# A change to a kernel

A Trainium2 kernel in raw Bass. Each change is traced through the code before it is run; then its result is given, and at the end why.

## The inputs

From the reference program:

~~~python
kernel_name = 'mk_adaln_d1_jaxref_r8_4f4051'
~~~

The reference program's inputs, by name, type and shape:

~~~text
L0_attn_x: float32 [4, 256, 256]
L0_attn_Wq: float32 [256, 256]
L0_attn_bq: float32 [256]
L0_attn_Wk: float32 [256, 256]
L0_attn_bk: float32 [256]
L0_attn_Wv: float32 [256, 256]
L0_attn_bv: float32 [256]
L0_attn_Wo: float32 [256, 256]
L0_attn_bo: float32 [256]
L0_ffn_w_router: float32 [8, 256]
L0_ffn_wg: float32 [8, 640, 256]
L0_ffn_wu: float32 [8, 640, 256]
L0_ffn_wd: float32 [8, 256, 640]
L0_ffn_sg: float32 [2, 640, 256]
L0_ffn_su: float32 [2, 640, 256]
L0_ffn_sd: float32 [2, 256, 640]
L0_c: float32 [4, 256]
L0_wmod: float32 [256, 1536]
~~~

## The kernel

This version passes the check below. Parts that the changes do not touch are left out, as marked.

~~~python
import concourse.bass as bass
from concourse import mybir
from contextlib import ExitStack
B, N, C = 4, 256, 256
H, D = 16, 16
P = 128
T = B * N
NT = T // P
TB = N // P
KC = C // P
GH = 4
G = H // GH
E, NSH, I = 8, 2, 640
IT = I // P
TC = 512
NCH = T // TC
# ... lines 17 to 19 left out
SA, CA, GA, SB, CB, GB = range(6)
WC = 2 * KC * P + C
TOPK = 2
SW = 2 * P
STEPS = TOPK * T // SW + E - 1
# ... lines 25 to 28 left out
VS = (H - 1) * HD + P
# ... lines 30 to 32 left out
def adaln_block_kernel(nc, x, c_t, wmod, wqk, bqk, low_rows, wv, bv, wo, bo, wr, experts, shared, out):
# ... lines 34 to 40 left out
    ds = bass.ds
# ... lines 42 to 44 left out
    with ctx:
        def sb(name, shape, dt=fp32, where=ctx):
            return where.enter_context(nc.sbuf_tensor(name, shape, dt))
        def sem(name):
            return ctx.enter_context(nc.semaphore(name))
        ident = sb("ident", [P, P])
        x_sb = sb("x_sb", [P, NT, C])
        gb_b = sb("gb_b", [P, B, C])
# ... lines 53 to 56 left out
        half = sb("half", [P, TB])
        cand = sb("cand", [P, NT, E])
        thr = sb("thr", [P, E, T // SW])
        before = sb("before", [P, E, E])
        step_no = sb("step_no", [1, STEPS, E])
        upper = sb("upper", [P, P], bf16)
        ones = sb("ones", [P, P], bf16)
        wr_hi = sb("wr_hi", [P, KC, P], f32r)
        wr_lo = sb("wr_lo", [P, KC, P], f32r)
# ... lines 66 to 98 left out
        h_hi = sb("h_hi", [P, KC, T], f32r)
        h_lo = sb("h_lo", [P, KC, T], f32r)
        a1 = ExitStack()
        bv_b = sb("bv_b", [P, C], where=a1)
        wqk_raw = sb("wqk_raw", [P, G, 2 * KC * P], where=a1)
# ... lines 104 to 106 left out
        zeros = sb("zeros", [P, C], where=a1)
        wqk_hi = sb("wqk_hi", [P, 2 * KC * P], f32r, where=a1)
        wqk_lo = sb("wqk_lo", [P, 2 * KC * P], f32r, where=a1)
# ... lines 110 to 114 left out
        a0 = ExitStack()
        mod_sb = sb("mod_sb", [P, 2, KC, B], where=a0)
        wmod_sb = sb("wmod_sb", [P, KC, 6 * C], where=a0)
        ct_sb = sb("ct_sb", [P, KC, B], where=a0)
        sc_sb = sb("sc_sb", [P, KC, B], where=a0)
        wr_sb = sb("wr_sb", [P, KC, P], where=a0)
        wv_raw = sb("wv_raw", [P, KC, C], where=a0)
        wv_hi = sb("wv_hi", [P, KC, C], f32r, where=a0)
        wv_lo = sb("wv_lo", [P, KC, C], f32r, where=a0)
# ... lines 124 to 131 stand in the diff
        nmax = sb("nmax", [P, SR, 4], where=a1)
        p_t = sb("p_t", [P, TR, 6 * P], where=a1)
# ... lines 134 to 139 stand in the diff
        ot_hi = sb("ot_hi", [P, 2, TB * C], f32r, where=a7)
        ot_lo = sb("ot_lo", [P, 2, TB * C], f32r, where=a7)
        a7.close()
        xn = sb("xn", [P, NT, C], where=a1)
        ga_b = sb("ga_b", [P, B, C], where=a1)
        sb_b = sb("sb_b", [P, B, C], where=a1)
        cb_b = sb("cb_b", [P, B, C], where=a1)
        wo_hi = sb("wo_hi", [P, KC, C], f32r, where=a1)
        wo_lo = sb("wo_lo", [P, KC, C], f32r, where=a1)
        bo_b = sb("bo_b", [P, C], where=a1)
        v_from = nc.sbuf_bytes_remaining
        v_sb = sb("v_sb", [P, NT, VS], where=a1)
        h_tok = v_sb[:, :, 0:C]
        late_to = nc.sbuf_bytes_remaining
        h_full = sb("h_full", [P, 2, KC, N], where=a1)
        wo_raw = sb("wo_raw", [P, KC, C], where=a1)
        a1.close()
        w_hi = sb("w_hi", [P, IT, WC], f32r)
        w_lo = sb("w_lo", [P, IT, WC], f32r)
        a4 = ExitStack()
        experts_from = nc.sbuf_bytes_remaining
        w_raw = sb("w_raw", [P, E, IT, WC], where=a4)
        w_bytes = 4 * IT * WC
        assert experts_from - late_from >= LATE_FROM * w_bytes and experts_from - late_to <= (E - 1) * w_bytes
        assert experts_from - v_from >= (E - 2) * w_bytes
        a4.close()
        y_in = sb("y_in", [P, NT, TOPK, C])
        mix = sb("mix", [P, NT, C])
# ... lines 168 to 176 stand in the diff
        s_sc = sem("s_sc")
# ... lines 178 to 184 stand in the diff
        s_rstd = sem("s_rstd")
        s_xn = sem("s_xn")
        s_xt = sem("s_xt")
        s_hhi = sem("s_hhi")
        s_hful = sem("s_hful")
        s_hlo = sem("s_hlo")
        s_wvs = sem("s_wvs")
        s_wos = sem("s_wos")
        s_vp = sem("s_vp")
        s_v = sem("s_v")
        s_wqkh = sem("s_wqkh")
        s_wqks = sem("s_wqks")
# ... lines 197 to 203 left out
        s_kd = [sem(f"s_kd{ch}") for ch in range(NCH)]
        s_wrs = sem("s_wrs")
# ... lines 206 to 230 left out
        s_zero = sem("s_zero")
# ... lines 232 to 262 left out
        s_yst = sem("s_yst")
# ... lines 264 to 269 left out
        s_c3 = sem("s_c3")
        s_res = sem("s_res")
        s_out = sem("s_out")
        UE = NCH * IT
# ... lines 274 to 279 stand in the diff
        def load_shared(sp, j):
            sp.dma_start(w_raw[:, SHARED_AT[j], :, :], shared[j].rearrange("p (i w) -> p i w", w=WC)).then_inc(s_ws[j], 16)
        def step_of(dram, k):
# ... lines 283 to 306 stand in the diff
            sp.wait_ge(s_h2l, B)
            sp.wait_ge(s_h2h, B)
            sp.wait_ge(s_htok, NT)
            load_shared(sp, 1)
# ... lines 311 to 318 left out
            sp.dma_start(xg[:, :, :], step_of(slots_x, 0)).then_inc(s_xg, 16)
            sp.wait_ge(s_gt, 1)
            sp.dma_start(xg[:, :, :], step_of(slots_x, 1)).then_inc(s_xg, 16)
            def store_step(k):
                sp.wait_ge(s_yo, k + 3)
                sp.sem_inc(s_own, 1)
                sp.dma_start(step_of(slots_y, k), y_out[:, :, :]).then_inc(s_yst, 16)
            with sp.Fori(0, STEPS - 2) as k:
                sp.wait_ge(s_gt, k + 2)
                sp.sem_inc(s_own, 1)
                sp.dma_start(xg[:, :, :], step_of(slots_x, k + 2)).then_inc(s_xg, 16)
                store_step(k)
            for k in range(STEPS - 2, STEPS):
                store_step(k)
            for n in range(NT):
                sp.wait_ge(s_res, n + 1)
                sp.dma_start(out_tiles[:, n, :], x_sb[:, n, :]).then_inc(s_out, 16)
            sp.wait_ge(s_out, 16 * NT)
        def inverse_deviation(pool, k):
# ... lines 338 to 369 stand in the diff
                      allow_small_or_imprecise_dtypes=True).then_inc(s_const, 1)
            pool.iota(step_no[:, :, :], pattern=[[1, STEPS], [0, E]], base=0, channel_multiplier=0,
                      allow_small_or_imprecise_dtypes=True).then_inc(s_const, 1)
            pool.memset(before[:, :, :], 1.0).then_inc(s_pstep, 1)
            pool.memset(upper[:, :], 1.0).then_inc(s_pstep, 1)
            pool.wait_ge(s_pstep, 6 + B)
            pool.affine_select(out=before[:, :, :], in_=before[:, :, :], compare_op=ALU.is_ge, fill=0.0,
# ... lines 377 to 384 stand in the diff
            pool.wait_ge(s_xn, NT)
            for b in range(B):
                pool.tensor_tensor(x_sb[:, TB * b:TB * b + TB, :], x_sb[:, TB * b:TB * b + TB, :],
                                   y_gated.rearrange("p a t c -> p (a t) c")[:, b:b + 1, :].to_broadcast([P, TB, C]),
                                   ALU.add).then_inc(s_xb, 1)
            for b in range(B):
                inverse_deviation(pool, B + b)
            for i in range(IT):
# ... lines 393 to 399 stand in the diff
                for j in range(TOPK):
                    pool.indirect_dma_start(slots_x[:, :], bass.IndirectOffsetOnAxis(ap=slot_i[j][:, n:n + 1], axis=0),
                                            h_tok[:, n, :], None).then_inc(s_scat, 16)
            pool.wait_ge(s_sh, 2)
            for n in range(NT):
                pool.tensor_tensor(y_shared[:, n, :], y_shared[:, n, :], gb_b[:, n // TB, :], ALU.mult).then_inc(s_shg, 1)
            for n in range(NT):
                pool.wait_ge(s_shg, n + 1)
                pool.tensor_tensor(x_sb[:, n, :], x_sb[:, n, :], y_shared[:, n, :], ALU.add).then_inc(s_x3, 1)
            pool.wait_ge(s_yst, 16 * (STEPS + 1))
# ... lines 410 to 421 left out
        def ln_norm(dve, k):
            dve.wait_ge(s_rstd, k + 1)
            for t in range(TB):
                n = TB * (k % B) + t
                dve.tensor_scalar(xn[:, n, :], x_sb[:, n, :], mv[:, n, 0:1], rstd[:, n:n + 1],
                                  ALU.subtract, ALU.mult).then_inc(s_xn, 1)
        def ln_transpose(pe, k):
            pe.wait_ge(s_xn, TB * (k + 1))
            if k >= 2:
                pe.wait_ge(s_hful, KC * (k - 1))
            for c in range(KC):
                for t in range(TB):
                    last = pe.transpose(ps[:, 6 + k % 2, c * N + t * P:c * N + (t + 1) * P],
                                        xn[:, TB * (k % B) + t, c * P:(c + 1) * P], ident[:, :])
            last.then_inc(s_xt, 1)
        def ln_high(act, k):
            b = k % B
            act.wait_ge(s_hful, KC * (k + 1))
            act.activation(h_hi[:, :, b * N:(b + 1) * N], h_full[:, k % 2, :, :], ACT.Copy).then_inc(s_hhi, 1)
        def ln_full(dve, k):
            b = k
            dve.wait_ge(s_xt, k + 1)
            if k >= 2:
                dve.wait_ge(s_hlo, k - 1)
            for c in range(KC):
                dve.tensor_scalar(h_full[:, k % 2, c, :], ps[:, 6 + k % 2, c * N:(c + 1) * N],
                                  mod_sb[:, 1, c, b:b + 1], mod_sb[:, 0, c, b:b + 1],
                                  ALU.mult, ALU.add).then_inc(s_hful, 1)
        def ln_low(dve, k):
            b = k % B
            dve.wait_ge(s_hhi, k + 1)
            dve.tensor_tensor(h_lo[:, :, b * N:(b + 1) * N], h_full[:, k % 2, :, :],
                              h_hi[:, :, b * N:(b + 1) * N].bitcast(fp32), ALU.subtract).then_inc(s_hlo, 1)
        def products(pe, dst, pairs, start=True, stop=True, skip=False):
            for j, (a, m) in enumerate(pairs):
                last = pe.matmul(dst, a, m, start=start and j == 0, stop=stop and j == len(pairs) - 1,
                                 skip_group_check=skip)
            return last
        def three(a_hi, a_lo, m_hi, m_lo):
            return [(a_hi, m_hi), (a_hi, m_lo), (a_lo, m_hi)]
# ... lines 462 to 470 left out
        def project_out(pe, b):
# ... lines 472 to 474 left out
            for t in range(TB):
                pairs = []
# ... lines 477 to 488 left out
        def channels_high(act, b):
            act.wait_ge(s_h2t, b + 1)
            act.activation(h_hi[:, :, b * N:(b + 1) * N], ps[:, b, :].rearrange("p (c n) -> p c n", c=KC),
                           ACT.Copy).then_inc(s_h2h, 1)
        def channels_low(dve, b):
            dve.wait_ge(s_h2h, b + 1)
            dve.tensor_tensor(h_lo[:, :, b * N:(b + 1) * N], ps[:, b, :].rearrange("p (c n) -> p c n", c=KC),
                              h_hi[:, :, b * N:(b + 1) * N].bitcast(fp32), ALU.subtract).then_inc(s_h2l, 1)
# ... lines 497 to 499 left out
            return (e + 1, i) if e >= 0 and i < (IT if e == 0 else 2) else None
        def next_weights(e, eid, i):
            if e == 1:
                return w_raw[:, SHARED_AT[1], i, :]
# ... lines 504 to 514 stand in the diff
                    o = (i * KC + c) * B
# ... lines 516 to 538 stand in the diff
                for k in range(KC):
                    w = slice((m * KC + k) * P, (m * KC + k + 1) * P)
                    pairs += three(wqk_hi[:, w], wqk_lo[:, w], h_hi[:, k, tok], h_lo[:, k, tok])
                products(pe, ps[:, bank, :], pairs).then_inc(done, 1)
            def project_k(g, ch, bank):
                pe.wait_ge(s_wqks, g + 1)
                pe.wait_ge(s_q, g * NCH + ch)
                project(1, g, ch, bank, s_projk)
            def project_q(g, ch, bank):
                pe.wait_ge(s_k, g * NCH + ch + 1)
                project(0, g, ch, bank, s_projq)
            def scores(g, u):
                b, pair = u // 2, u % 2
                if u % (UN // NCH) == 0:
                    ch = u // (UN // NCH)
                    pe.wait_ge(s_q, g * NCH + ch + 1)
# ... lines 555 to 572 left out
            def values(g, u):
# ... lines 574 to 577 left out
                for i in range(2):
                    first = (2 * pair + i) * HD
                    for qt in range(TB):
                        blocks = [(i, 0)] if qt == 0 else [(2 + 2 * i, 0), (3 + 2 * i, 1)]
                        o = (2 * qt + i) * P
                        last = products(pe, ps[:, 6, o:o + P],
                                        [(p_t[:, u % TR, blk * P:(blk + 1) * P],
                                          v_sb[:, TB * b + kt, ds(g * GH * HD + first, P)]) for blk, kt in blocks])
                last.then_inc(s_pv, 1)
            def group(g, last=False):
                for u in range(UN):
# ... lines 589 to 592 left out
                    if not (last and over):
                        transposes(g + over, ahead)
                    values(g, u)
                    if u in PROJ_K and not last:
# ... lines 597 to 622 stand in the diff
                    pe.wait_ge(s_v, B)
            transposes(0, 0)
            with pe.Fori(0, G - 1) as g:
                group(g)
            group(G - 1, last=True)
            pe.wait_ge(s_at, 1 + G * UN)
            pe.wait_ge(s_wos, 2)
# ... lines 630 to 636 left out
            pe.wait_ge(s_wrs, 2)
            for ch in range(NCH):
                pe.wait_ge(s_h2l, (ch + 1) * TC // N)
                tok = slice(ch * TC, (ch + 1) * TC)
                pairs = []
# ... lines 642 to 645 left out
            def gate_up(u):
# ... lines 647 to 651 left out
                tok = slice(ch * TC, (ch + 1) * TC)
                for part in range(2):
                    pairs = []
# ... lines 655 to 706 left out
            def step_gate_up(k, i, odd):
# ... lines 708 to 710 left out
                for part in range(2):
                    pairs = []
# ... lines 713 to 738 left out
            with pe.Fori(0, STEPS // 2) as pair:
                for odd in range(2):
                    k = pair * 2 + odd
                    step_tokens(k + 1, 7)
                    step_products(k, odd)
            step_products(STEPS - 1, 0, last=True)
# ... lines 745 to 771 stand in the diff
                act.activation(wqk_hi[:, :], wqk_raw[:, ds(g, 1), :].rearrange("p a w -> p (a w)"),
                               ACT.Copy).then_inc(s_wqkh, 1)
            def k_high(g, ch, bank, first=False):
                tok = slice(ch * TC, (ch + 1) * TC)
                act.wait_ge(s_projk, g * NCH + ch + 1)
                if not first:
                    act.wait_ge(s_kd[ch], g * GH * 16)
                act.sem_inc(s_own, 1)
                act.activation(k_parts[:, 0, tok], ps[:, bank, :], ACT.Identity, bias=bqk_sb[:, 2, ds(g, 1)]).then_inc(s_khi, 1)
            def q_high(g, ch, bank, first=False):
                tok = slice(ch * TC, (ch + 1) * TC)
                act.wait_ge(s_projq, g * NCH + ch + 1)
                if not first:
                    act.wait_ge(s_q, g * NCH + ch + 1 - NCH)
                act.sem_inc(s_own, 1)
                act.activation(q_sub[:, tok], ps[:, bank, :], ACT.Identity,
                               scale=low_sb[:, 0:1], bias=bqk_sb[:, 1, ds(g, 1)]).then_inc(s_qsub, 1)
# ... lines 789 to 797 left out
            def weights_out(g, u):
                act.wait_ge(s_t, g * UN + u + 1)
                act.activation(p_t[:, u % TR, 0:3 * P], ps[:, 4, 0:3 * P], ACT.Copy).then_inc(s_pta, 1)
            def group(g, last=False):
                for u in range(UN):
# ... lines 803 to 809 left out
                    over, ahead = divmod(u + 2, UN)
                    if not (last and over):
                        exps(g + over, ahead)
# ... lines 813 to 821 stand in the diff
            with act.Fori(0, G - 1) as g:
                group(g)
            group(G - 1, last=True)
            for b in range(B):
# ... lines 826 to 828 left out
                act.activation(ot_hi[:, b % 2, :], ps[:, 4 + b % 2, :], ACT.Copy).then_inc(s_oth, 1)
            def shared_high(i):
                act.activation(w_hi[:, i, :], w_raw[:, SHARED_AT[0], i, :], ACT.Copy).then_inc(s_wh, 1)
# ... lines 832 to 838 left out
            act.activation(lg_t[:, :], ps[0:E, 4:6, :].rearrange("p a w -> p (a w)"), ACT.Copy).then_inc(s_lgt, 1)
            for u in range(NSH * UE):
# ... lines 841 to 847 left out
                if split_tile(u):
# ... lines 849 to 857 left out
                    act.activation(w_hi[:, i, :], next_weights(e, eid, i), ACT.Copy).then_inc(s_wh, 1)
# ... lines 859 to 861 left out
                act.activation(act_hi[:, u % 2, :], act_f[:, u % 2, :], ACT.Copy).then_inc(s_ah, 1)
            def step_tokens_high(k, odd, bank):
                act.wait_ge(s_gt, k + 1)
                act.activation(xt_hi[odd][:, :, :], ps[:, bank, :].rearrange("p (c w) -> p c w", c=KC),
                               ACT.Copy).then_inc(s_xth, 1)
            step_tokens_high(0, 0, 0)
            act.wait_ge(s_dn, NSH * UE)
            act.activation(y_shared[:, 0:NT // 2, :], ps[:, 4:6, :].rearrange("p a (t c) -> p (a t) c", c=C),
                           ACT.Copy).then_inc(s_sh, 1)
            def step_out(k, odd):
                act.wait_ge(s_rdn, (k + 1) * IT)
                act.wait_ge(s_yst, 16 * (k + 1))
                act.activation(y_out[:, :, :], ps[:, 5 + odd, :].rearrange("p (t c) -> p t c", c=C),
                               ACT.Copy).then_inc(s_yo, 1)
            def step_hidden(k, odd, first=False, last=False):
                for i in range(IT):
                    ring = (odd + i) % 2
                    act.wait_ge(s_rgu, k * IT + i + 1)
                    act.activation(r_f[:, ring, :], ps[:, i, 0:SW], ACT.Silu).then_inc(s_rsilu, 1)
                    if i < LEAD or not last:
# ... lines 882 to 884 left out
                        act.activation(w_hi[:, tile, :], next_weights(2, eid, tile), ACT.Copy).then_inc(s_wh, 1)
                    act.wait_ge(s_rau, k * IT + i + 1)
                    act.activation(r_hi[:, i, :], r_f[:, ring, :], ACT.Copy).then_inc(s_rah, 1)
# ... lines 888 to 892 left out
            with act.Fori(0, STEPS // 2 - 1) as pair:
                for odd in (1, 0):
                    step_hidden(pair * 2 + (2 - odd), odd)
            step_hidden(STEPS - 2, 1)
            step_hidden(STEPS - 1, 0, last=True)
            step_out(STEPS - 1, 0)
            for n in range(NT):
                act.wait_ge(s_yin[n], 16 * TOPK)
# ... lines 901 to 951 stand in the diff
                                  wqk_hi[:, :].bitcast(fp32), ALU.subtract).then_inc(s_wqks, 1)
            def k_low(g, ch, bank):
                tok = slice(ch * TC, (ch + 1) * TC)
                dve.wait_ge(s_khi, g * NCH + ch + 1)
                dve.scalar_tensor_tensor(out=k_parts[:, 1, tok], in0=ps[:, bank, :], scalar=bqk_sb[:, 2, ds(g, 1)],
                                         in1=k_parts[:, 0, tok].bitcast(fp32), op0=ALU.add, op1=ALU.subtract).then_inc(s_k, 1)
            def q_strips(g, ch, bank):
                tok = slice(ch * TC, (ch + 1) * TC)
                dve.wait_ge(s_qsub, g * NCH + ch + 1)
                dve.scalar_tensor_tensor(out=q_st[:, tok], in0=ps[:, bank, :], scalar=bqk_sb[:, 0, ds(g, 1)],
                                         in1=q_sub[:, tok].bitcast(fp32), op0=ALU.add, op1=ALU.subtract).then_inc(s_q, 1)
            def masked(g, u):
                pair = u % 2
                dve.wait_ge(s_s, g * UN + u + 1)
                dve.sem_inc(s_own, 1)
# ... lines 967 to 976 left out
                dve.tensor_scalar(nmax[:, u % SR, :], rmax[:, u % SR, :], -SCALE, None, ALU.mult).then_inc(s_nm, 1)
# ... lines 978 to 980 left out
            def normalise(g, u):
# ... lines 982 to 986 left out
                for qt in range(TB):
                    last = dve.tensor_tensor(
                        attn[:, TB * b + qt, ds(g * GH * D + pair * 2 * D, 2 * D)].rearrange("p (h d) -> p h d", d=D),
                        o[:, qt, :, 0:D],
                        rsum[:, u % TR, 2 * qt:2 * qt + 2].unsqueeze(2).to_broadcast([P, 2, D]), ALU.mult)
                last.then_inc(s_at, 1)
            def group(g, last=False):
                for u in range(UN):
# ... lines 995 to 997 left out
                    if not last:
                        if u == 0:
                            group_weights_low(g + 1)
                        if u - 1 in PROJ_K:
                            k_low(g + 1, PROJ_K[u - 1], PROJ_BANK)
                        if u - 1 in PROJ_Q:
                            q_strips(g + 1, PROJ_Q[u - 1], PROJ_BANK)
                    over, ahead = divmod(u + 1, UN)
# ... lines 1006 to 1023 stand in the diff
            group(G - 1, last=True)
            def attention_low(b):
                dve.wait_ge(s_oth, b + 1)
                dve.tensor_tensor(ot_lo[:, b % 2, :], ps[:, 4 + b % 2, :], ot_hi[:, b % 2, :].bitcast(fp32),
                                  ALU.subtract).then_inc(s_otl, 1)
            def gated(b):
# ... lines 1030 to 1032 left out
                dve.tensor_tensor(y_gated[:, b % 2, :, :], ps[:, 6 + b % 2, :].rearrange("p (t c) -> p t c", c=C),
                                  ga_b[:, b:b + 1, :].to_broadcast([P, TB, C]), ALU.mult).then_inc(s_yg, 1)
            def residual(b):
                dve.wait_ge(s_yg, b + 1)
                tiles = slice(TB * b, TB * b + TB)
                dve.tensor_tensor(x_sb[:, tiles, :], x_sb[:, tiles, :], y_gated[:, b % 2, :, :], ALU.add).then_inc(s_x2, 1)
                dve.wait_ge(s_x2, b + 1)
                ln_stats(dve, B + b)
            def modulated(b):
                dve.wait_ge(s_mv, TB * (B + b + 1))
                for t in range(TB):
                    n = TB * b + t
                    dve.scalar_tensor_tensor(out=h_mean[:, b % 2, t, :], in0=x_sb[:, n, :], scalar=mv[:, n, 0:1],
                                             in1=cb_b[:, b, :], op0=ALU.subtract, op1=ALU.mult).then_inc(s_hstep, 1)
                dve.wait_ge(s_rstd, B + b + 1)
                for t in range(TB):
                    n = TB * b + t
                    dve.wait_ge(s_hstep, n + 1)
                    dve.scalar_tensor_tensor(out=h_tok[:, n, :], in0=h_mean[:, b % 2, t, :], scalar=rstd[:, n:n + 1],
                                             in1=sb_b[:, b, :], op0=ALU.mult, op1=ALU.add).then_inc(s_htok, 1)
# ... lines 1053 to 1079 left out
            def second():
# ... lines 1081 to 1083 left out
                dve.tensor_tensor(chosen[:, :, :], rt["m1"][:, :, :], rt["m2"][:, :, :], ALU.add).then_inc(s_rk_in, 1)
# ... lines 1085 to 1089 left out
            def slots():
# ... lines 1091 to 1094 left out
                step(dve.tensor_tensor(ahead[:, :, :], before[:, :, :], blocks[:, :].unsqueeze(1).to_broadcast([P, E, E]),
                                       ALU.mult), R)
                step(dve.tensor_reduce(first_block[:, :], ahead[:, :, :], AX.X, ALU.add), R)
                step(dve.scalar_tensor_tensor(out=rt["slot"][:, :, :], in0=first_block[:, :].unsqueeze(1).to_broadcast([P, NT, E]),
                                              scalar=float(SW), in1=rank[:, 0:NT, :],
                                              op0=ALU.mult, op1=ALU.add), R)
                for j in ("1", "2"):
                    step(dve.tensor_tensor(rt["u" + j][:, :, :], rt["m" + j][:, :, :], rt["slot"][:, :, :], ALU.mult), R)
                    step(dve.tensor_reduce(rv["f" + j][:, :], rt["u" + j][:, :, :], AX.X, ALU.add), R)
                    dve.tensor_copy(slot_i[int(j) - 1][:, :], rv["f" + j][:, :]).then_inc(s_slot, 1)
            def step_experts():
                step(dve.tensor_tensor(end_block[:, :], first_block[:, :], blocks[:, :], ALU.add), R)
                step(dve.tensor_tensor(past[:, :, :], end_block[0:1, :].unsqueeze(1).to_broadcast([1, STEPS, E]),
                                       step_no[:, :, :], ALU.is_le), R)
# ... lines 1109 to 1115 stand in the diff
                    dve.tensor_scalar(rt["z"][:, :, :], ps[:, u % 2, 0:NT * E].rearrange("p (n e) -> p n e", e=E),
                                      -1.0, EXP_MAX, ALU.mult, ALU.min).then_inc(s_rz, 1)
                if u == RK_AT:
                    dve.wait_ge(s_rk, 1)
                    step(dve.tensor_copy(rank[:, :, :], ps[:, u % 2, 0:(NT + 1) * E].rearrange("p (n e) -> p n e", e=E)), s_rkc)
                dve.wait_ge(s_silu, u + 1)
                dve.tensor_tensor(act_f[:, u % 2, :], act_f[:, u % 2, :], ps[:, 2 + u % 2, :], ALU.mult).then_inc(s_au, 1)
                if u >= 1 and split_tile(u - 1):
# ... lines 1124 to 1129 left out
                    dve.tensor_tensor(w_lo[:, i, :], next_weights(e, eid, i), w_hi[:, i, :].bitcast(fp32),
                                      ALU.subtract).then_inc(s_wlo, 1)
                dve.wait_ge(s_ah, u + 1)
                dve.tensor_tensor(act_lo[:, u % 2, :], act_f[:, u % 2, :], act_hi[:, u % 2, :].bitcast(fp32),
                                  ALU.subtract).then_inc(s_al, 1)
# ... lines 1135 to 1146 left out
            def step_tokens_low(k, odd, bank):
                dve.wait_ge(s_xth, k + 1)
                dve.tensor_tensor(xt_lo[odd][:, :, :], ps[:, bank, :].rearrange("p (c w) -> p c w", c=KC),
                                  xt_hi[odd][:, :, :].bitcast(fp32), ALU.subtract).then_inc(s_xtl, 1)
# ... lines 1151 to 1153 left out
            def step_hidden(k, odd, last=False):
                for i in range(IT):
                    ring = (odd + i) % 2
                    dve.wait_ge(s_rsilu, k * IT + i + 1)
                    dve.tensor_tensor(r_f[:, ring, :], r_f[:, ring, :], ps[:, i, SW:2 * SW], ALU.mult).then_inc(s_rau, 1)
                    if i < LEAD or not last:
# ... lines 1160 to 1163 left out
                        dve.tensor_tensor(w_lo[:, tile, :], next_weights(2, eid, tile), w_hi[:, tile, :].bitcast(fp32),
                                          ALU.subtract).then_inc(s_wlo, 1)
# ... lines 1166 to 1183 left out
def kernel(**inputs):
# ... lines 1185 to 1194 left out
    wqk = np.stack([wq, wk], 1).reshape(G, 2, P, KC, P).transpose(4, 0, 1, 3, 2)
# ... lines 1196 to 1223 left out
~~~

## The check

Each version is built for the chip and then run in the instruction-level simulator with its race detector on. The run must end, and the outputs must be finite and agree with the reference within bounds. A version can fail by a data race, a semaphore race, a deadlock, NaN or inf, wrong values, a read of memory that it has not written, or a refusal by the build. The simulator fills memory that was never written with NaN and refuses most reads of bytes that still belong to an earlier tile. The race detector takes semaphore waits and drains, with what follows from them, as order. Queue order serves between TensorE's matmuls and transposes, except in the row-tile case below; on another engine it does not order a compute instruction's write after an earlier compute instruction's read, whatever the distance. It also counts as data races, when nothing orders them, two engines on one PSUM bank and 32-partition quadrant, reads included; two matmuls from different row tiles of one tiling mode into one bank and quadrant; and two Pool instructions in which different Q7 cores both read or both write the same 16 partitions, the cores being counted from each operand's start partition. A wait on an engine's compute instruction covers its earlier compute instructions. Most reads of SBUF or PSUM bytes last written under another tensor's name are refused, padding included.

## Change 1, to the kernel above

~~~diff
--- before.py
+++ after.py
@@ -124,8 +124,6 @@
         rows = sb("rows", [B, 2, C], where=a0)
         gate_abs = sb("gate_abs", [B, 2, C], where=a0)
         gate_sign = sb("gate_sign", [B, 2, C], where=a0)
-        rows_fin = sb("rows_fin", [B, 4, C], where=a0)
-        sel = sb("sel", [B, B, P], where=a0)
         a0.close()
         p_sb = sb("p_sb", [P, SR, 6 * P], where=a1)
         rmax = sb("rmax", [P, SR, 4], where=a1)
@@ -134,6 +132,9 @@
         rsum = sb("rsum", [P, TR, 4], where=a1)
         late_from = nc.sbuf_bytes_remaining
         attn = sb("attn", [P, NT, C], where=a1)
+        a8 = ExitStack()
+        rows_fin = sb("rows_fin", [B, 4, C], where=a8)
+        a8.close()
         h_mean = sb("h_mean", [P, 2, TB, C], where=a1)
         y_gated = sb("y_gated", [P, 2, TB, C], where=a1)
         a7 = ExitStack()
@@ -168,9 +169,13 @@
         ps = ctx.enter_context(nc.psum_tensor("ps", [P, 8, 512], fp32))
         s_xload = [sem(f"s_xload{b}") for b in range(B)]
         s_small = sem("s_small")
-        s_wmod = sem("s_wmod")
+        s_ct = sem("s_ct")
+        s_wmod = [sem(f"s_wmod{j}") for j in range(2)]
+        s_ident = sem("s_ident")
+        s_zeros = sem("s_zeros")
+        s_rows = sem("s_rows")
         s_wvl = sem("s_wvl")
-        s_wqkl = sem("s_wqkl")
+        s_wqkl = [sem(f"s_wqkl{j}") for j in range(2)]
         s_wol = sem("s_wol")
         s_const = sem("s_const")
         s_pstep = sem("s_pstep")
@@ -178,7 +183,6 @@
         s_modp = sem("s_modp")
         s_mod = sem("s_mod")
         s_gstep = sem("s_gstep")
-        s_gbp = sem("s_gbp")
         s_gb = sem("s_gb")
         s_st = sem("s_st")
         s_mv = sem("s_mv")
@@ -274,6 +278,7 @@
         QB = (0, 2 * P)
         slots_x = nc.dram_tensor("slots_x", (STEPS * SW, C), fp32).ap()
         slots_y = nc.dram_tensor("slots_y", (STEPS * SW, C), fp32).ap()
+        rows_dram = nc.dram_tensor("rows_dram", (B, 4, C), fp32).ap()
         block = ctx.enter_context(nc.Block())
         def load_expert(sp, e):
             sp.dma_start(w_raw[:, e, :, :], experts[e].rearrange("p (i w) -> p i w", w=WC)).then_inc(s_we[e], 16)
@@ -283,24 +288,33 @@
             return dram[ds(k * SW, SW), :].rearrange("(t p) c -> p t c", p=P)
         @block.sync
         def _(sp):
-            for b in range(B):
+            def load_x(b):
                 sp.dma_start(x_sb[:, TB * b:TB * b + TB, :], x_tiles[:, TB * b:TB * b + TB, :]).then_inc(s_xload[b], 16)
+            load_x(0)
+            load_x(1)
+            sp.dma_start(wqk_raw[:, 0, :], wqk[:, 0, :]).then_inc(s_wqkl[0], 16)
+            load_x(2)
+            load_x(3)
             sp.dma_start(wv_raw[:, :, :], wv).then_inc(s_wvl, 16)
-            sp.dma_start(wqk_raw[:, :, :], wqk).then_inc(s_wqkl, 16)
+            sp.dma_start(wqk_raw[:, 1:G, :], wqk[:, 1:G, :]).then_inc(s_wqkl[1], 16)
             sp.dma_start(wo_raw[:, :, :], wo).then_inc(s_wol, 16)
-            sp.wait_ge(s_const, 1)
-            sp.dma_start(slots_x.rearrange("(p r) c -> p r c", p=P),
-                         zeros[:, :].unsqueeze(1).to_broadcast([P, STEPS * SW // P, C])).then_inc(s_zero, 16)
-            sp.sem_inc(s_yst, 16)
             sp.wait_ge(s_kdz, 2)
-            with sp.Fori(0, G) as g:
+            def k_to_strips(g):
                 for ch in range(NCH):
                     sp.wait_ge(s_k, g * NCH + ch + 1)
                     for r in range(GH):
                         rows_r, tok = slice(STR * r, STR * r + STR), slice(ch * TC, (ch + 1) * TC)
                         sp.dma_start(kd[rows_r, :, r, tok].bitcast(fp32), k_parts[rows_r, :, tok].bitcast(fp32)).then_inc(s_kd[ch], 16)
+            slots_by_row = slots_x.rearrange("(p r) c -> p r c", p=P)
+            third = STEPS * SW // P // (G - 1)
+            sp.wait_ge(s_zeros, 1)
+            with sp.Fori(0, G - 1) as g:
+                k_to_strips(g)
+                sp.dma_start(slots_by_row[:, ds(g * third, third), :],
+                             zeros[:, :].unsqueeze(1).to_broadcast([P, third, C])).then_inc(s_zero, 16)
+            k_to_strips(G - 1)
             sp.wait_ge(s_at, 1 + G * UN)
-            sp.wait_ge(s_zero, 16)
+            sp.wait_ge(s_zero, 16 * (G - 1))
             load_shared(sp, 0)
             for e in range(LATE_FROM):
                 load_expert(sp, e)
@@ -338,32 +352,34 @@
             t = slice(TB * (k % B), TB * (k % B) + TB)
             pool.wait_ge(s_mv, TB * (k + 1))
             pool.tensor_scalar(var_eps[:, t], mv[:, t, 1], EPS, None, ALU.add).then_inc(s_pstep, 1)
-            pool.wait_ge(s_pstep, 5 + k if k < B else 7 + k)
+            pool.wait_ge(s_pstep, 4 + k if k < B else 7 + k)
             pool.tensor_tensor(rstd[:, t], var_eps[:, t], half[:, :], ALU.pow).then_inc(s_rstd, 1)
         @block.gpsimd
         def _(pool):
-            pool.memset(zeros[:, :], 0.0).then_inc(s_const, 1)
             pool.memset(ident[:, :], 0.0).then_inc(s_pstep, 1)
-            pool.memset(sel[:, :, :], 0.0).then_inc(s_pstep, 1)
             pool.memset(mask[:, :], 0.0).then_inc(s_pstep, 1)
-            pool.memset(v_sb[:, :, :], 0.0).then_inc(s_pstep, 1)
-            pool.memset(half[:, :], -0.5).then_inc(s_const, 1)
-            pool.memset(ones[:, :], 1.0).then_inc(s_const, 1)
-            pool.wait_ge(s_pstep, 4)
+            pool.memset(half[:, :], -0.5).then_inc(s_pstep, 1)
+            pool.memset(zeros[:, :], 0.0).then_inc(s_zeros, 1)
+            pool.wait_ge(s_pstep, 3)
             pool.affine_select(out=ident[:, :], in_=ident[:, :], compare_op=ALU.not_equal, fill=1.0,
-                               base=0, pattern=[[-1, P]], channel_multiplier=1).then_inc(s_const, 1)
-            pool.affine_select(out=sel[:, :, :], in_=sel[:, :, :], compare_op=ALU.not_equal, fill=1.0,
-                               base=0, pattern=[[-1, B], [0, P]], channel_multiplier=1).then_inc(s_const, 1)
+                               base=0, pattern=[[-1, P]], channel_multiplier=1).then_inc(s_ident, 1)
             for blk, sign in ((0, 1), (1, -1), (2, 1)):
                 m = mask[:, blk * P:(blk + 1) * P]
                 pool.affine_select(out=m, in_=m, compare_op=ALU.is_ge, fill=NEG_INF / SCALE,
                                    base=0, pattern=[[-sign, P]], channel_multiplier=sign).then_inc(s_const, 1)
+            for k in range(B):
+                inverse_deviation(pool, k)
             for part in range(2):
                 pool.memset(kd[:, part, :, :].bitcast(fp32), 0.0).then_inc(s_kdz, 1)
+            pool.memset(v_sb[:, :, :], 0.0).then_inc(s_pstep, 1)
+            pool.wait_ge(s_pstep, 4 + B)
             heads = v_sb[:, :, 0:H * HD].rearrange("p n (h d) -> p n h d", d=HD)[:, :, :, D:HD]
             pool.memset(heads, 1.0).then_inc(s_const, 1)
-            for k in range(B):
-                inverse_deviation(pool, k)
+            pool.memset(ones[:, :], 1.0).then_inc(s_const, 1)
+            pool.wait_ge(s_wrs, 1)
+            pool.tensor_tensor(wr_lo[:, :, :], wr_sb[:, :, :], wr_hi[:, :, :].bitcast(fp32), ALU.subtract).then_inc(s_wrs, 1)
+            pool.wait_ge(s_wos, 1)
+            pool.tensor_tensor(wo_lo[:, :, :], wo_raw[:, :, :], wo_hi[:, :, :].bitcast(fp32), ALU.subtract).then_inc(s_wos, 1)
             pool.iota(cand[:, :, :], pattern=[[0, NT], [1, E]], base=-E, channel_multiplier=0,
                       allow_small_or_imprecise_dtypes=True).then_inc(s_const, 1)
             pool.iota(thr[:, :, :], pattern=[[0, E], [SW, T // SW]], base=0, channel_multiplier=0,
@@ -377,8 +393,13 @@
                                base=-1, pattern=[[1, E], [-1, E]], channel_multiplier=0).then_inc(s_const, 1)
             pool.affine_select(out=upper[:, :], in_=upper[:, :], compare_op=ALU.is_ge, fill=0.0,
                                base=-1, pattern=[[1, P]], channel_multiplier=-1).then_inc(s_const, 1)
-            pool.wait_ge(s_gb, 4)
-            pool.wait_ge(s_small, 16 * 6)
+            pool.wait_ge(s_gstep, 7)
+            pool.dma_start(rows_dram, rows_fin[:, :, :]).then_inc(s_rows, 16)
+            pool.wait_ge(s_rows, 16)
+            for i, dst in enumerate((ga_b, gb_b, sb_b, cb_b)):
+                pool.dma_start(dst[:, :, :], rows_dram[:, i, :].partition_broadcast(P)).then_inc(s_gb, 16)
+            pool.wait_ge(s_gb, 16 * 4)
+            pool.wait_ge(s_small, 16 * 5)
             pool.tensor_tensor(y_gated.rearrange("p a t c -> p (a t) c"), ga_b[:, :, :],
                                bo_b[:, :].unsqueeze(1).to_broadcast([P, B, C]), ALU.mult).then_inc(s_xb, 1)
             pool.wait_ge(s_xb, 1)
@@ -393,7 +414,7 @@
                 pool.wait_ge(s_wh, i + 1)
                 pool.tensor_tensor(w_lo[:, i, :], w_raw[:, SHARED_AT[0], i, :], w_hi[:, i, :].bitcast(fp32),
                                    ALU.subtract).then_inc(s_wlo, 1)
-            pool.wait_ge(s_zero, 16)
+            pool.wait_ge(s_zero, 16 * (G - 1))
             pool.wait_ge(s_slot, TOPK)
             pool.wait_ge(s_htok, NT)
             for n in range(NT):
@@ -504,11 +525,11 @@
             return w_raw[:, ds(eid, 1), i, :].rearrange("p a w -> p (a w)")
         PROJ_K, PROJ_Q = {1: 0, 5: 1}, {2: 0, 6: 1}
         PROJ_BANK = 7
-        FIRST_BANKS = ((7, 6), (5, 4))
+        FIRST_BANKS = ((5, 4), (7, 6))
         @block.tensor
         def _(pe):
             pe.wait_ge(s_sc, 1)
-            pe.wait_ge(s_wmod, 16)
+            pe.wait_ge(s_wmod[0], 16)
             for i, m in enumerate((SA, CA)):
                 for c in range(KC):
                     col = m * C + c * P
@@ -516,23 +537,27 @@
                     last = products(pe, ps[:, 0, o:o + B],
                                     [(wmod_sb[:, k, col:col + P], sc_sb[:, k, :]) for k in range(KC)])
             last.then_inc(s_modp, 1)
-            for i, m in enumerate((GA, GB, SB, CB)):
-                last = products(pe, ps[0:B, 1 + 4 * (i // 2), (i % 2) * C:(i % 2 + 1) * C],
-                                [(sc_sb[:, k, :], wmod_sb[:, k, m * C:(m + 1) * C]) for k in range(KC)])
-            last.then_inc(s_modp, 1)
-            pe.wait_ge(s_const, 5)
-            for b in range(2):
+            pe.wait_ge(s_ident, 1)
+            for b in range(B):
                 ln_transpose(pe, b)
-            pe.wait_ge(s_gstep, 7)
-            for i in range(4):
-                if i >= 2:
-                    pe.wait_ge(s_gb, i - 1)
-                for b in range(B):
-                    last = pe.matmul(ps[:, 2 + 2 * (i % 2) + b // 2, (b % 2) * C:(b % 2 + 1) * C], sel[:, b, :],
-                                     rows_fin[:, i, :], start=True, stop=True)
-                last.then_inc(s_gbp, 1)
-                if i < 2:
-                    ln_transpose(pe, 2 + i)
+            def rows_by_batch():
+                pe.wait_ge(s_wmod[1], 16)
+                pe.wait_ge(s_mod, 2)
+                for i, m in enumerate((GA, GB, SB, CB)):
+                    last = products(pe, ps[0:B, i // 2, (i % 2) * C:(i % 2 + 1) * C],
+                                    [(sc_sb[:, k, :], wmod_sb[:, k, m * C:(m + 1) * C]) for k in range(KC)])
+                last.then_inc(s_modp, 1)
+            def value_products(b):
+                pe.wait_ge(s_hlo, b + 1)
+                if b >= 2:
+                    pe.wait_ge(s_v, b - 1)
+                for t in range(TB):
+                    tok = slice((TB * b + t) * P, (TB * b + t + 1) * P)
+                    pairs = []
+                    for k in range(KC):
+                        pairs += three(h_hi[:, k, tok], h_lo[:, k, tok], wv_hi[:, k, :], wv_lo[:, k, :])
+                    last = products(pe, ps[:, 2 + b % 2, t * C:(t + 1) * C], pairs)
+                last.then_inc(s_vp, 1)
             def project(m, g, ch, bank, done):
                 tok = slice(ch * TC, (ch + 1) * TC)
                 pairs = []
@@ -597,26 +622,17 @@
                         project_k(g + 1, PROJ_K[u], PROJ_BANK)
                     if u in PROJ_Q and not last:
                         project_q(g + 1, PROJ_Q[u], PROJ_BANK)
-            pe.wait_ge(s_gb, 4)
             pe.wait_ge(s_wqks, 1)
             for ch in range(NCH):
                 pe.wait_ge(s_hlo, (ch + 1) * TC // N)
                 project(1, 0, ch, FIRST_BANKS[ch][0], s_projk)
                 project(0, 0, ch, FIRST_BANKS[ch][1], s_projq)
-            pe.wait_ge(s_wvs, 2)
-            pe.wait_ge(s_mod, 2)
-            pe.wait_ge(s_gstep, 1)
-            for b in range(B):
-                pe.wait_ge(s_hlo, b + 1)
-                if b >= 2:
-                    pe.wait_ge(s_v, b - 1)
-                for t in range(TB):
-                    tok = slice((TB * b + t) * P, (TB * b + t + 1) * P)
-                    pairs = []
-                    for k in range(KC):
-                        pairs += three(h_hi[:, k, tok], h_lo[:, k, tok], wv_hi[:, k, :], wv_lo[:, k, :])
-                    last = products(pe, ps[:, 2 + b % 2, t * C:(t + 1) * C], pairs)
-                last.then_inc(s_vp, 1)
+                if ch == 0:
+                    pe.wait_ge(s_wvs, 2)
+                for b in range(ch * TC // N, (ch + 1) * TC // N):
+                    value_products(b)
+            rows_by_batch()
+            pe.wait_ge(s_gstep, 3)
             for u in range(3):
                 scores(0, u)
                 if u == 0:
@@ -745,27 +761,23 @@
         @block.scalar
         def _(act):
             act.sem_inc(s_yo, 2)
-            act.dma_start(ct_sb[:, :, :], c_t).then_inc(s_small, 16)
-            act.dma_start(wmod_sb[:, :, :], wmod).then_inc(s_wmod, 16)
+            act.dma_start(ct_sb[:, :, :], c_t).then_inc(s_ct, 16)
+            act.dma_start(wmod_sb[:, :, 0:2 * C], wmod[:, :, 0:2 * C]).then_inc(s_wmod[0], 16)
             act.dma_start(bqk_sb[:, :, :], bqk).then_inc(s_small, 16)
             act.dma_start(low_sb[:, :], low_rows).then_inc(s_small, 16)
             act.dma_start(bv_b[:, :], bv.partition_broadcast(P)).then_inc(s_small, 16)
             act.dma_start(bo_b[:, :], bo.partition_broadcast(P)).then_inc(s_small, 16)
+            act.dma_start(wmod_sb[:, :, 2 * C:6 * C], wmod[:, :, 2 * C:6 * C]).then_inc(s_wmod[1], 16)
             act.dma_start(wr_sb[:, :, :], wr).then_inc(s_small, 16)
-            act.wait_ge(s_small, 16 * 6)
+            act.wait_ge(s_ct, 16)
             act.activation(sc_sb[:, :, :], ct_sb[:, :, :], ACT.Silu).then_inc(s_sc, 1)
-            act.activation(wr_hi[:, :, :], wr_sb[:, :, :], ACT.Copy).then_inc(s_wrs, 1)
-            act.wait_ge(s_wvl, 16)
-            act.activation(wv_hi[:, :, :], wv_raw[:, :, :], ACT.Copy).then_inc(s_wvs, 1)
-            act.wait_ge(s_wol, 16)
-            act.activation(wo_hi[:, :, :], wo_raw[:, :, :], ACT.Copy).then_inc(s_wos, 1)
-            act.wait_ge(s_wqkl, 16)
+            act.wait_ge(s_wqkl[0], 16)
             act.activation(wqk_hi[:, :], wqk_raw[:, 0, :], ACT.Copy).then_inc(s_wqkh, 1)
             for b in range(B):
+                if b == 2:
+                    act.wait_ge(s_wvl, 16)
+                    act.activation(wv_hi[:, :, :], wv_raw[:, :, :], ACT.Copy).then_inc(s_wvs, 1)
                 ln_high(act, b)
-            for i, dst in enumerate((ga_b, gb_b, sb_b, cb_b)):
-                act.wait_ge(s_gbp, i + 1)
-                act.activation(dst[:, :, :], ps[:, 2 + 2 * (i % 2):4 + 2 * (i % 2), :], ACT.Copy).then_inc(s_gb, 1)
             def group_weights_high(g):
                 act.wait_ge(s_projq, g * NCH)
                 act.sem_inc(s_own, 1)
@@ -813,9 +825,15 @@
                     over, ahead = divmod(u + 1, UN)
                     if not (last and over):
                         weights_out(g + over, ahead)
+            act.wait_ge(s_small, 16 * 5)
             for ch in range(NCH):
                 k_high(0, ch, FIRST_BANKS[ch][0], first=True)
                 q_high(0, ch, FIRST_BANKS[ch][1], first=True)
+            act.activation(wr_hi[:, :, :], wr_sb[:, :, :], ACT.Copy).then_inc(s_wrs, 1)
+            act.wait_ge(s_wol, 16)
+            act.activation(wo_hi[:, :, :], wo_raw[:, :, :], ACT.Copy).then_inc(s_wos, 1)
+            act.wait_ge(s_wqkl[1], 16)
+            act.wait_ge(s_wrs, 2)
             exps(0, 0)
             weights_out(0, 0)
             exps(0, 1)
@@ -901,51 +919,57 @@
                 act.activation(y_in[:, n, 0, :], y_in[:, n, 0, :], ACT.Copy, scale=rv["c1"][:, n:n + 1]).then_inc(s_c1, 1)
         @block.vector
         def _(dve):
-            dve.wait_ge(s_const, 9)
             dve.sem_inc(s_at, 1)
             steps = {}
             def step(ins, s):
                 steps[s.name] = steps.get(s.name, 0) + 1
                 ins.then_inc(s, 1)
                 dve.wait_ge(s, steps[s.name])
+            def modulation():
+                dve.wait_ge(s_modp, 1)
+                half_cols = KC * B
+                flat = mod_sb[:, :, :, :].rearrange("p a c b -> p (a c b)")
+                dve.tensor_copy(flat[:, 0:half_cols], ps[:, 0, 0:half_cols]).then_inc(s_mod, 1)
+                dve.tensor_scalar(flat[:, half_cols:2 * half_cols], ps[:, 0, half_cols:2 * half_cols], 1.0, None,
+                                  ALU.add).then_inc(s_mod, 1)
+                dve.wait_ge(s_mod, 2)
+            def rows_out():
+                dve.wait_ge(s_modp, 2)
+                dve.tensor_copy(rows[:, 0:2, :], ps[0:B, 0, :].rearrange("b (i c) -> b i c", c=C)).then_inc(s_gstep, 1)
+                dve.tensor_copy(rows_fin[:, 2, :], ps[0:B, 1, 0:C]).then_inc(s_gstep, 1)
+                dve.tensor_scalar(rows_fin[:, 3, :], ps[0:B, 1, C:2 * C], 1.0, None, ALU.add).then_inc(s_gstep, 1)
+            def gates():
+                dve.wait_ge(s_gstep, 3)
+                dve.scalar_tensor_tensor(out=gate_abs[:, :, :], in0=rows[:, 0:2, :], scalar=-1.0, in1=rows[:, 0:2, :],
+                                         op0=ALU.mult, op1=ALU.max).then_inc(s_gstep, 1)
+                dve.tensor_scalar(gate_sign[:, :, :], rows[:, 0:2, :], 0.0, 2.0, ALU.is_ge, ALU.mult).then_inc(s_gstep, 1)
+                dve.wait_ge(s_gstep, 5)
+                dve.tensor_scalar(gate_sign[:, :, :], gate_sign[:, :, :], 1.0, None, ALU.subtract).then_inc(s_gstep, 1)
+                dve.wait_ge(s_gstep, 6)
+                dve.scalar_tensor_tensor(out=rows_fin[:, 0:2, :], in0=gate_abs[:, :, :], scalar=0.25, in1=gate_sign[:, :, :],
+                                         op0=ALU.max, op1=ALU.mult).then_inc(s_gstep, 1)
+                dve.wait_ge(s_gstep, 7)
             for b in range(B):
                 dve.wait_ge(s_xload[b], 16)
                 ln_stats(dve, b)
                 if b >= 1:
                     ln_norm(dve, b - 1)
+                if b == 1:
+                    modulation()
+                if b == 2:
+                    dve.wait_ge(s_wqkh, 1)
+                    dve.tensor_tensor(wqk_lo[:, :], wqk_raw[:, 0, :], wqk_hi[:, :].bitcast(fp32), ALU.subtract).then_inc(s_wqks, 1)
+                    ln_full(dve, 0)
+            ln_full(dve, 1)
+            ln_low(dve, 0)
             ln_norm(dve, B - 1)
-            dve.wait_ge(s_modp, 1)
-            ss = KC * B
-            flat = mod_sb[:, :, :, :].rearrange("p a c b -> p (a c b)")
-            dve.tensor_copy(flat[:, 0:ss], ps[:, 0, 0:ss]).then_inc(s_mod, 1)
-            dve.tensor_scalar(flat[:, ss:2 * ss], ps[:, 0, ss:2 * ss], 1.0, None, ALU.add).then_inc(s_mod, 1)
-            dve.wait_ge(s_modp, 2)
-            dve.tensor_copy(rows[:, 0:2, :], ps[0:B, 1, :].rearrange("b (i c) -> b i c", c=C)).then_inc(s_gstep, 1)
-            dve.tensor_copy(rows_fin[:, 2, :], ps[0:B, 5, 0:C]).then_inc(s_gstep, 1)
-            dve.tensor_scalar(rows_fin[:, 3, :], ps[0:B, 5, C:2 * C], 1.0, None, ALU.add).then_inc(s_gstep, 1)
-            dve.wait_ge(s_gstep, 3)
-            dve.scalar_tensor_tensor(out=gate_abs[:, :, :], in0=rows[:, 0:2, :], scalar=-1.0, in1=rows[:, 0:2, :],
-                                     op0=ALU.mult, op1=ALU.max).then_inc(s_gstep, 1)
-            dve.tensor_scalar(gate_sign[:, :, :], rows[:, 0:2, :], 0.0, 2.0, ALU.is_ge, ALU.mult).then_inc(s_gstep, 1)
-            dve.wait_ge(s_gstep, 5)
-            dve.tensor_scalar(gate_sign[:, :, :], gate_sign[:, :, :], 1.0, None, ALU.subtract).then_inc(s_gstep, 1)
-            dve.wait_ge(s_gstep, 6)
-            dve.scalar_tensor_tensor(out=rows_fin[:, 0:2, :], in0=gate_abs[:, :, :], scalar=0.25, in1=gate_sign[:, :, :],
-                                     op0=ALU.max, op1=ALU.mult).then_inc(s_gstep, 1)
-            dve.wait_ge(s_mod, 2)
-            dve.wait_ge(s_wrs, 1)
-            dve.tensor_tensor(wr_lo[:, :, :], wr_sb[:, :, :], wr_hi[:, :, :].bitcast(fp32), ALU.subtract).then_inc(s_wrs, 1)
+            ln_low(dve, 1)
+            ln_full(dve, 2)
             dve.wait_ge(s_wvs, 1)
             dve.tensor_tensor(wv_lo[:, :, :], wv_raw[:, :, :], wv_hi[:, :, :].bitcast(fp32), ALU.subtract).then_inc(s_wvs, 1)
-            dve.wait_ge(s_wqkh, 1)
-            dve.tensor_tensor(wqk_lo[:, :], wqk_raw[:, 0, :], wqk_hi[:, :].bitcast(fp32), ALU.subtract).then_inc(s_wqks, 1)
-            dve.wait_ge(s_wos, 1)
-            dve.tensor_tensor(wo_lo[:, :, :], wo_raw[:, :, :], wo_hi[:, :, :].bitcast(fp32), ALU.subtract).then_inc(s_wos, 1)
-            ln_full(dve, 0)
-            for b in range(B):
-                if b + 1 < B:
-                    ln_full(dve, b + 1)
-                ln_low(dve, b)
+            ln_full(dve, 3)
+            ln_low(dve, 2)
+            ln_low(dve, 3)
             def group_weights_low(g):
                 dve.wait_ge(s_wqkh, g + 1)
                 dve.tensor_tensor(wqk_lo[:, :], wqk_raw[:, ds(g, 1), :].rearrange("p a w -> p (a w)"),
@@ -1006,18 +1030,27 @@
                     if not (last and over):
                         weights_out(g + over, ahead)
                     normalise(g, u)
-            for ch in range(NCH):
-                k_low(0, ch, FIRST_BANKS[ch][0])
-                q_strips(0, ch, FIRST_BANKS[ch][1])
-            for b in range(B):
+            def values_out(b):
                 dve.wait_ge(s_vp, b + 1)
                 for t in range(TB):
                     last = dve.tensor_tensor(v_sb[:, TB * b + t, 0:H * HD].rearrange("p (h d) -> p h d", d=HD)[:, :, 0:D],
                                              ps[:, 2 + b % 2, t * C:(t + 1) * C].rearrange("p (h d) -> p h d", d=D),
                                              bv_b[:, :].rearrange("p (h d) -> p h d", d=D), ALU.add)
                 last.then_inc(s_v, 1)
+            for ch in range(NCH):
+                if ch == 0:
+                    dve.wait_ge(s_small, 16 * 5)
+                k_low(0, ch, FIRST_BANKS[ch][0])
+                q_strips(0, ch, FIRST_BANKS[ch][1])
+                if ch == 0:
+                    dve.wait_ge(s_const, 4)
+                for b in range(ch * TC // N, (ch + 1) * TC // N):
+                    values_out(b)
+            rows_out()
             for u in range(3):
                 masked(0, u)
+            gates()
+            dve.wait_ge(s_wrs, 2)
             weights_out(0, 0)
             with dve.Fori(0, G - 1) as g:
                 group(g)
@@ -1109,7 +1142,7 @@
                 step(dve.tensor_reduce(step_e[:, :], past[:, :, :], AX.X, ALU.add), R)
                 step(dve.tensor_scalar(step_c[:, :], step_e[:, :], E - 1.0, None, ALU.min), R)
                 dve.tensor_copy(step_i[:, :], step_c[:, :]).then_inc(s_steps, 1)
-            dve.wait_ge(s_const, 14)
+            dve.wait_ge(s_const, 10)
             for u in range(NSH * UE):
                 if u == LG_AT:
                     dve.wait_ge(s_lgs, 1)
~~~

### Trace

1. Hunks in order.
- `rows_fin` leaves a0 for a new a8 above `attn`; `sel` goes.
- Semaphores: `s_ct`, `s_ident`, `s_zeros`, `s_rows` added; `s_wmod`, `s_wqkl` become pairs; `s_gbp` goes. DRAM `rows_dram` added.
- Sync queue: loads reordered, `wqk` split. The single zeroing DMA of `slots_x` becomes three inside the strip loop. The block `wait_ge(s_const, 1)`, zero DMA, `sp.sem_inc(s_yst, 16)` is deleted. `s_zero` waits become 48.
- Pool: `s_pstep` and `s_const` recounted; `wr_lo` and `wo_lo` move here; gate rows go through DRAM to `ga_b`, `gb_b`, `sb_b`, `cb_b`, with `s_gb` now 64.
- Tensor: `FIRST_BANKS` swapped; row products into banks 0 and 1, after the value products.
- Scalar: small loads split, `wr_hi`/`wo_hi` later, the gate copies gone.
- Vector: `modulation`, `rows_out`, `gates`, `values_out` interleaved; last `s_const` wait 10.

2. Placement of `rows_fin`. It takes 4*256*4 = 4096 bytes above `attn`, the same size as `h_mean` (2*2*256*4), which starts at the same address. Could `h_mean` be written while the DMA still reads `rows_fin`? Pool waits `s_rows` 16 and then `s_gb` 64 before its `s_xb` increments. The first lines of `gated`, where vector would wait on them, are left out. `y_gated` itself is written by Pool before vector overwrites it, so such a wait is expected there.
a0 now ends near 25.7 KB; SR and TR are left out, so `rows_fin` may lie over `gate_sign`. The final gate instruction reads `gate_sign` and writes `rows_fin` afterwards. Rows 2 and 3 of `rows_fin` start 2048 bytes higher. With SR=3, TR=2 and no padding, rows 0:2 coincide with `gate_sign` element for element. No printed line shows a harmful overlap.

3. a0 reuse by `p_sb` and `p_t`. `masked(0, u)` writes bytes of `wmod_sb`, which PE reads in `rows_by_batch`. `rows_out` waits `s_modp` 2 before that. Vector's own reads of `mod_sb` are covered because PE waits `s_gstep` 3 before `scores`, and `masked` waits `s_s`. `wr_sb` has two readers, ended by `s_wrs` 2, which both scalar and vector await before `weights_out(0, 0)`. `wv_raw` readers are covered by PE's `s_wvs` 2. Closed.

4. Pool counts. `s_pstep`: ident, mask, half give 3. Deviations wait 4+k and raise it to 7; the `v_sb` memset gives 8 = 4+B; `before` and `upper` give 10 = 6+B. Then k=4 adds one to 11 = 7+4. `s_const`: three mask selects, `heads` 4, `ones` 5, three iotas 8, two selects 10. Vector's waits of 4 and 10 match. `s_small` has bqk, low, bv, bo, wr: 5*16.

5. PSUM. Row products write bank 0 after `s_mod` 2, so the modulation reads are over. `project` for ch 0 uses banks 5 and 4, which nothing used before it. For ch 1 it uses 7 and 6 after `s_hlo` 4; each `ln_low` follows `s_hhi`, which follows `s_hful`, so `ln_full` has finished with the transposes. Value products use 2 and 3, guarded by `s_v`. `rows_out` reads 0 and 1, and PE awaits `s_gstep` 3 before `scores`. `values(0, 0)` writes bank 6 after `s_v` B, and `values_out(3)` follows `q_strips(0, 1)`. No conflict appears.

6. Early cycles? Vector does `ln_norm(0)` and `modulation` at b=1, `ln_norm(1)` and `ln_full(0)` at b=2, and `ln_full(1)` after b=3. PE's `ln_transpose(2)` needs `s_hful` 2, given by `ln_full(0)`. `ln_full(2)` needs `s_hlo` 1, given by `ln_low(0)`. Scalar's `wv_hi` waits for `s_wvl`, behind `ln_high(0)` and `ln_high(1)`. Scalar awaits `s_wrs` 2; Pool awaits `s_wrs` 1, issued earlier by scalar. The front end makes progress.

7. Zeroing. STEPS = 2*1024/256 + 7 = 15; 15*256/128 = 30 rows per partition; `third` = 10, three trips cover 0–9, 10–19, 20–29. `s_zero` reaches 48, and both consumers await the full 48. That agrees with the Trainium skill's DMA page, by which only the full count shows that all the data landed. `s_zeros` 1 precedes the loop. Closed for the data.

8. The other line of the deleted block was `sp.sem_inc(s_yst, 16)`. Does something else supply that initial credit? The new lines never name `s_yst`. Its printed uses are:
- `store_step(k)`: `sp.wait_ge(s_yo, k + 3)`, then the DMA `.then_inc(s_yst, 16)`;
- `step_out(k)`: `act.wait_ge(s_yst, 16 * (k + 1))`, then `.then_inc(s_yo, 1)`;
- Pool: `pool.wait_ge(s_yst, 16 * (STEPS + 1))`, that is 256.
Before the change, the credit of 16 plus 15 stores of 16 made exactly 256, so the Pool wait accounts for every increment and leaves no room for a hidden one.

9. First trip after the change. `act.sem_inc(s_yo, 2)` sets `s_yo` to 2. `step_out(0)` waits `s_yst` ≥ 16, but `s_yst` is 0. The only source is `store_step(0)`, which waits `s_yo` ≥ 3. Value 3 comes only from `step_out(0)`. Each waits on the other. In a middle trip, k=7, scalar would want 128 while seven stores give only 112. At the end Pool would want 256 against 240. Could sync store once in advance? Its Fori issues `store_step(0)` on the first trip behind that same wait, so no.

10. Can some earlier fault be met first? The gate DMAs: `rows_fin` is complete at `s_gstep` 7, `rows_dram` is read after `s_rows` 16, and the shapes [4,4,256] and [128,4,256] agree. The split `wqk` is read for group 0 after `s_wqkl[0]` and for later groups after `s_wqkl[1]`. The moved Pool subtractions are SBUF only, so the Trainium skill's ban on GpSimd touching PSUM is respected. Nothing earlier is found, apart from the unseen waits of step 2.

11. Weighing: the lost credit on `s_yst` is certain on every schedule, and stops scalar at `step_out(0)`, sync at `store_step(0)`, and then Tensor, Vector and Pool behind them. The possible hidden overlap of step 2 ranks well below it. The forecast is a deadlock in the expert steps, with the attention part having run normally.

Verdict before the run: it deadlocks (chance of passing: 3 in 100).

### Result

The version failed with a data race.

~~~text
RaceCondition: Single-core race (core 0)
WRITE(w_raw) without proper synchronization with prior op READ(wo_raw) which is Pool instruction #28, but this WRITE is only synchronized with Pool instructions through #27. The current op is SDMA packets on HWDGE queue of SP (qSPDynamicHW) engines 0,1,2,3,4,5,6,7,8,9,10,11,12,13,14,15 (#43 on engine 0).
Prior Instruction I-221 :  PL TensorTensor wait:S[s_wos]>=1 out=[dt.float32r@wo_lo_set:[[512, 128], [1, 512]]] in=[dt.float32@wo_raw_set:[[512, 128], [1, 512]], dt.float32@wo_hi_set:[[512, 128], [1, 512]]] op=AluOpType.subtract  update:S[s_wos]++1
Current Instruction I-104 :  SP DMACopy wait:S[s_zero]>=48 out=[dt.float32@w_raw_set+26880:[[30720, 128], [1, 3840]]] in=[dt.float32@in_shared_set:[[3840, 128], [1, 3840]]] queue=qSPDynamicHW mode=Copy oob_is_err=True cce_op=AluOpType.bypass single_packet=False ant_dge_precooked=True  update:S[s_ws0]+=16
~~~

## Trying a fix

`load_shared(sp, 0)`, I-104, writes slot 7 of `w_raw` (26880 / 3840) over `wo_raw`, while Pool's I-221, instruction #28, may still read it for `wo_lo`. The change moved that subtraction from vector, where `s_at` ended it, to Pool. Sync's `s_at` and `s_zero` waits reach Pool only through #27, likely the `wr_lo` subtraction, which vector awaits by `s_wrs` 2. I-221 raises `s_wos` to 2, so sync must await that before the load. A wait on vector would also order it, but would hold attention needlessly. The same patch restores the `s_yst` credit: `step_out(0)` needs 16, `store_step(0)` needs `s_yo` 3, and Pool's 256 is 16 + 15 * 16. Sync can give it here, before any store.

~~~diff
--- before.py
+++ after.py
@@ -316,4 +316,6 @@
             sp.wait_ge(s_at, 1 + G * UN)
             sp.wait_ge(s_zero, 16 * (G - 1))
+            sp.wait_ge(s_wos, 2)
+            sp.sem_inc(s_yst, 16)
             load_shared(sp, 0)
             for e in range(LATE_FROM):
~~~

Sync then knows that Pool's #28 has ended, and later expert loads on its queue inherit that order. `s_wos` ends at 2 without needing anything from the loads, so no cycle arises. The credit of 16 precedes all stores, restoring the old count of 256. No space changes. The remaining risk is a third fault in the expert part, behind unseen waits on the gate rows or the new `rows_fin` bytes; a pass looks likelier. Chance of passing: 84 in 100.

The patched version passed the check.

The pass confirms that sync's `s_wos` wait orders the reported pair; the version was not run on a chip. That wait cures the race, and Pool keeps the subtraction. It gives up an overlap of the shared load, and of the loads behind it on sync's queue, with an unfinished `wo_lo`. The credit line rests on the printed counts, since no run tested it alone. "Needlessly" fits a vector wait before attention; one just before vector's `group(G - 1, last=True)` would also serve.

## Why change 1 failed

The rule is the check's: a wait on an engine's compute instruction covers that instruction and its earlier compute instructions, not the next. Before the change the `wo_lo` subtraction stood on vector ahead of its attention work, so the `s_at` wait covered it.

The credit on `s_yst` has a rule of its own: when two waits each need the other's increment, they hang as they stand unless one increment comes from outside the pair, here sync's own `sem_inc`.

The Trainium skill's overview calls unsynchronised access to the same memory a real hazard. Here Pool would have to lag by the whole attention part to read overwritten weights, so harm on a chip is possible but unclear, and not run.

The trace in hindsight. Step 10 went wrong. It looked at the moved subtraction into `wo_lo` and closed it on "SBUF only", a question of legality. It did not ask whether the orders which protected the read moved with it. Step 3 covered reuse of a0 but never the a1 tensors that `w_raw` overlies. `wo_raw` is declared with `where=a1`, last before `a1.close()`, and the asserts beside `w_raw` place its last slot at or above `late_to`, where `h_full` and `wo_raw` stand. Listing sync's waits before `load_shared(sp, 0)` would have shown none that follows Pool's last `s_wos` increment.

The lost `s_yst` credit of steps 8 and 9 is sound on the printed lines, but `step_out` and `store_step` come after the shared load, so the race is met first. The deadlock itself was not run: the patched version restores the credit together with the wait. Step 11's forecast of a normal run up to the expert steps was false.

To carry over. When a read moves to another engine, find what later overwrites those bytes, including through a tensor laid over a closed stack, and check that the writer's waits reach the new engine's instruction.
